# A change to a kernel

A Trainium2 kernel in raw Bass. Each change is traced through the code before it is run; then its result is given, and at the end why.

## The inputs

From the reference program:

~~~python
kernel_name = 'mk_seq_postln_d1_jaxref_r8_99d7b2'
~~~

The reference program's inputs, by name, type and shape:

~~~text
L0_attn_x: float32 [32, 256, 128]
L0_attn_qkv_w: float32 [384, 128]
L0_attn_qkv_b: float32 [384]
L0_attn_proj_w: float32 [128, 128]
L0_attn_proj_b: float32 [128]
L0_ffn_ln1_w: float32 [128]
L0_ffn_c_attn_w: float32 [128, 384]
L0_ffn_c_proj_w: float32 [128, 128]
L0_ffn_ln2_w: float32 [128]
L0_ffn_router_w: float32 [128, 8]
L0_ffn_w1: float32 [128, 2048]
L0_ffn_w2: float32 [2048, 128]
~~~

## The kernel

This version passes the check below. Parts that the changes do not touch are left out, as marked.

~~~python
import numpy as np
import concourse.bass as bass
from concourse import mybir
from contextlib import ExitStack
C = 128
SEQ, T = 32, 256
H, HD = 16, 8
E, F = 8, 256
P = 128
QUADS, J = 4, 4
PAIR = 2 * T
PAIRS = SEQ * T // PAIR
TILES = PAIR // P
NF = E * F // P
DATA = 3 * 32
ROWS = DATA + H
MSCALE = 64.0
MASKED = 60000.0
DIAG = 1024.0
EPS = 1e-5
SCALE = HD ** -0.5
class Ring:
    def __init__(self, slots, base):
        self.slots, self.base, self.used = slots, base, 0
    def next(self):
        i = self.used
        self.used += 1
        return i % self.slots, self.base + (i + 1)
    def freed(self, i):
        return self.base + (i + 3)
class Turn:
    def __init__(self, i, off):
        self.i, self.off = i, off
    def __call__(self, per, k):
        return self.i * per + (self.off * per + k + 1)
    def raw(self, per, k):
        return self.i * per + (self.off * per + k)
    def index(self):
        return self.i + self.off if self.off else self.i
def merge(*lists):
    keyed = []
    for n, steps in enumerate(lists):
        keyed += [((k + 0.5) / len(steps), n, k, s) for k, s in enumerate(steps)]
    return [x[3] for x in sorted(keyed, key=lambda x: x[:3])]
def turn_steps():
    def maxima(s, b):
        return [(s, "max", b, q, qt) for q in range(QUADS) for qt in range(2)] + [(s, "mt", b)]
    def weights(s, b):
        out = []
        for u in range(8):
            out.append((s, "exp", b, u))
            if u == 6:
                out.append((s, "uev", b, 0))
            if u >= 2:
                out.append((s, "pv", b, u - 2))
        return out + [(s, "pv", b, 6), (s, "pv", b, 7), (s, "uev", b, 1), (s, "ut", b, 0), (s, "ut", b, 1)]
    down = [("M", "down", g, t) for g in range(2) for t in range(TILES)]
    route = [("M", k) for k in ("ln", "z", "in", "logits", "route1", "e2", "route2")]
    up = [("M", "up", c) for c in range(NF // 2)]
    before_b = [("B", k) for k in ("ln", "z", "in", "qk", "v", "stow")] + [("B", "pack", c) for c in range(3)]
    return (
        merge(route + up, maxima("A", 0) + maxima("A", 1), before_b)
        + merge(weights("A", 0) + weights("A", 1), maxima("B", 0) + merge(weights("B", 0), maxima("B", 1)), down[:5])
        + merge([("A", "ot"), ("A", "proj"), ("A", "ln"), ("A", "out"), ("A0", "load"), ("A0", "in"), ("A0", "xpb"), ("A0", "qk"), ("A0", "split"), ("A0", "v"), ("A0", "stow")] + [("A0", "pack", c) for c in range(3)] + [],
                weights("B", 1), down[5:] + [("M", "ln2"), ("M", "out"), ("M", "store")])
        + [("B", "ot"), ("B", "proj"), ("B", "x12")]
    )
SECTIONS = [
    (0, 1, {"A0": 0, "W0": 0}),
    (1, 2, {"A0": 0, "A": -1, "W1": 0}),
    (2, 3, {"A0": 0, "A": -1, "B": -2, "W2": 0}),
    (3, PAIRS, {"A0": 0, "A": -1, "B": -2, "M": -3}),
    (PAIRS, PAIRS + 1, {"A": -1, "B": -2, "M": -3}),
    (PAIRS + 1, PAIRS + 2, {"B": -2, "M": -3}),
    (PAIRS + 2, PAIRS + 3, {"M": -3}),
]
def d_units(s, step, *args):
    if step == "max":
        return 1 if s == "B" and args[2] == 0 else 2
    if step == "qk":
        return 4 if s == "A0" else 2
    return int(step in ("in", "v", "mt", "ut", "ot", "proj", "logits", "down"))
def a_units(s, step, *args):
    return int(step in ("exp", "up"))
def sections():
    out = []
    for lo, hi, offs in SECTIONS:
        steps = []
        for x in turn_steps():
            if x[0] in offs:
                steps.append(x)
            if x == ("A0", "load") and "W0" in offs:
                steps.append(("W0", "load"))
            if x == ("A", "exp", 0, 3) and "W1" in offs:
                steps.append(("W1", "make"))
        if "W2" in offs:
            steps.insert(0, ("W2", "use"))
        d_at, a_at, nd, na = {}, {}, 0, 0
        for x in steps:
            d_at[x], a_at[x] = nd, na
            nd, na = nd + d_units(*x), na + a_units(*x)
        assert nd % 2 == 0 and na % 2 == 0
        out.append((lo, hi, offs, steps, d_at, a_at, nd, na))
    return out
PACKS = 16 * (3 + 3 * J)
def program(nc, x, w_a, b_cols, bv_row, proj_a, pb_row, ln1, w_b, proj_b, ln2, router, w1, w2,
            ident, rope, mask, ones_rows, out):
    f32, f16 = mybir.dt.float32, mybir.dt.float16
    ALU, ACT, AX = mybir.AluOpType, mybir.ActivationFunctionType, mybir.AxisListType
    x_v = x.rearrange("(n t p) c -> n p t c", t=TILES, p=P)
    out_v = out.rearrange("(n t p) c -> n p t c", t=TILES, p=P)
    ctx = ExitStack()
    with ctx:
        def sb(name, shape, dt=f32):
            return ctx.enter_context(nc.sbuf_tensor(name, shape, dt))
        def sem(name):
            return ctx.enter_context(nc.semaphore(name))
# ... lines 118 to 127 left out
        projs = {"A": sb("proj_as", [P, C]), "B": sb("proj_bs", [P, C])}
# ... lines 129 to 131 left out
        lnw = {"B": sb("ln1s", [P, 1]), "M": sb("ln2s", [P, 1])}
# ... lines 133 to 139 left out
        L = {}
        for s in "AB":
            L[s] = dict(
# ... lines 143 to 153 left out
                scratch=nc.dram_tensor(f"scratch{s}", [2, 2, P, PAIR], f16, kind="Internal").ap(),
# ... lines 155 to 179 left out
        turn_ = sb("turn_", [P, TILES])
        sel = sb("sel", [P, 2, TILES, E])
        rest = sb("rest", [P, TILES, E])
        diff = sb("diff", [P, TILES])
        ed = sb("ed", [P, TILES])
        den = sb("den", [P, TILES])
        wts = sb("wts", [P, 2, TILES])
        gsel = sb("gsel", [P, 2, TILES, E])
        gate = sb("gate", [P, TILES, E])
        d_ps = [ctx.enter_context(nc.psum_tensor(f"d_ps{i}", [P, 512], f32)) for i in range(2)]
        a_ps = [ctx.enter_context(nc.psum_tensor(f"a_ps{i}", [P, 1024], f32)) for i in range(2)]
        u_ps = {s: ctx.enter_context(nc.psum_tensor(f"u_ps{s}", [P, 2, T], f32)) for s in "AB"}
        loaded = sem("loaded")
        loaded_b = sem("loaded_b")
        rows_set = sem("rows_set")
        wait_carried = sem("wait_carried")
        consts = sem("consts")
        zeroed = sem("zeroed")
        split_w = sem("split_w")
        d_full, d_free = sem("d_full"), sem("d_free")
        a_full, a_free = sem("a_full"), sem("a_free")
        counted = []
        def csem(name, start=1):
            counted.append((sem(name), start))
            return counted[-1][0]
        x_loaded = csem("x_loaded")
        xpb_done = csem("xpb_done")
        split_done = csem("split_done")
        out_stored = csem("out_stored")
        out_done = csem("out_done")
        x1_done = csem("x1_done")
        S = {}
        for s in "AB":
            S[s] = {k: csem(f"{k}_{s}", 4 if k == "pv_done" else 1) for k in (
                "stored",
                "packed",
                "pv_done",
                "u_done",
            )}
            S[s]["mrows"] = [csem(f"mrows{b}_{s}") for b in range(2)]
        x12_done = csem("x12_done")
        masked = csem("masked")
        z_done = {s: csem(f"z_done{s}") for s in "BM"}
        stats_done = {k: csem(f"stats_done_{k}") for k in ("a", "b", "m", "o")}
        rstd_done = {k: csem(f"rstd_done_{k}") for k in ("a", "b", "m", "o")}
        diff_done, ed_done, gate_done = csem("diff_done"), csem("ed_done"), csem("gate_done")
        summed = csem("summed", 2)
        dve_link = {s: sem(f"dve_link_{s}") for s in ("A0", "A", "B", "M")}
        pool_link = {s: sem(f"pool_link_{s}") for s in ("A0", "A", "B", "M")}
        DVE_LINKS = {"A0": 1, "A": 5, "B": 9, "M": 18, "W0": 0, "W1": 0, "W2": 0}
        POOL_LINKS = {"A0": 4, "A": 1, "B": 1, "M": 18, "W0": 0, "W1": 0, "W2": 0}
        loads_a = ((wa_f, w_a), (idf[:, :], ident), (bcol[:, :], b_cols), (ropes[:, :, :], rope),
                   (bv[:, :], bv_row.partition_broadcast(P)), (pb[:, :], pb_row.partition_broadcast(P)),
                   (projs["A"][:, :], proj_a))
        loads_b = ((wb_f, w_b), (w1_f, w1), (rt_f, router), (masks[:, :], mask), (lnw["B"][:, :], ln1),
                   (projs["B"][:, :], proj_b), (lnw["M"][:, :], ln2), (w2s[:, :, :], w2))
        plan = sections()
        class Now:
            def __init__(self, i, section, base, links):
                lo, _, offs, _, self.d_at, self.a_at, nd, na = section
                self.turn = {s: Turn(i, o) for s, o in offs.items()}
                self.d = Ring(2, (i - lo) * nd + base[0] if isinstance(i, int) else i * nd + (base[0] - lo * nd))
                self.a = Ring(2, (i - lo) * na + base[1] if isinstance(i, int) else i * na + (base[1] - lo * na))
                self.first = "W0" in offs
                self.per, self.k = links, {s: 0 for s in offs}
            def d_done(self, *step, unit=0):
                return self.d.freed(self.d_at[step] + unit)
            def a_done(self, *step):
                return self.a.freed(self.a_at[step])
            def d_before(self):
                return self.d.base + 2
            def a_before(self):
                return self.a.base + 2
            def link(self, s):
                self.k[s] += 1
                return self.turn[s].raw(self.per[s], self.k[s])
            def end(self):
                for s, k in self.k.items():
                    assert self.per is None or k == self.per[s], (s, k, self.per[s])
        def walk(eng, do, links=None):
            base = [0, 0]
            for section in plan:
                lo, hi, _, steps, _, _, nd, na = section
                def turn(i):
                    now = Now(i, section, tuple(base), links)
                    for step in steps:
                        do(now, *step)
                    now.end()
                if hi - lo == 1:
                    turn(lo)
                else:
                    with eng.Fori(lo, hi) as i:
                        turn(i)
                base[0] += (hi - lo) * nd
                base[1] += (hi - lo) * na
        block = ctx.enter_context(nc.Block())
        @block.sync
        def _(sp):
            for dst, src in loads_a:
                sp.dma_start(dst, src).then_inc(loaded, 16)
            def constant_rows(n, s):
                sp.wait_ge(zeroed, n)
                sp.dma_start(L[s]["kz"][DATA:ROWS, :, :, :], ones_rows).then_inc(rows_set, 16)
            def do(now, stage, step, *args):
                t = now.turn[stage]
                s = "A" if stage == "A0" else stage
                if (stage, step) == ("A0", "load"):
                    sp.wait_ge(d_free, now.d_before())
                    sp.sem_inc(wait_carried, 1)
                    sp.wait_ge(xpb_done, t(1, 0))
                    sp.sem_inc(wait_carried, 1)
                    sp.dma_start(xin[:, :, :], x_v[t.index(), :, :, :]).then_inc(x_loaded, 16)
                    if now.first:
                        constant_rows(1, "A")
                if (stage, step) == ("W0", "load"):
                    for dst, src in loads_b:
                        sp.dma_start(dst, src).then_inc(loaded_b, 16)
                if (stage, step) == ("W1", "make"):
                    constant_rows(2, "B")
                if step == "stow":
                    B, Z = L[s], S[s]
                    sp.wait_ge(Z["packed"], t(PACKS, 0))
                    sp.sem_inc(wait_carried, 1)
                    for w in range(2):
                        if s == "A":
                            sp.wait_ge(split_done, t(2, w + 1))
                        else:
                            sp.wait_ge(d_free, now.d_done("B", "qk", unit=w))
                        sp.dma_start(B["scratch"][w].rearrange("h p n -> p h n"), B["qs"][:, w, :, :]).then_inc(Z["stored"], 16)
                if step == "pack":
                    c, = args
                    B, Z = L[s], S[s]
                    if c == 0:
                        sp.wait_ge(Z["pv_done"], t(16, 3))
                        sp.sem_inc(wait_carried, 1)
                        sp.wait_ge(Z["stored"], t(32, 32))
                    h_q, h_k = ((0, 0), (0, 1), (1, 0))[c]
                    sp.dma_start(B["qp"][32 * c:32 * c + 32, :, :],
                                 B["scratch"][0][h_q].rearrange("(q r) n -> r q n", q=QUADS)).then_inc(Z["packed"], 16)
                    for j in range(J):
                        r = 32 * c + HD * j
                        sp.dma_start(B["kz"][r:r + HD, :, j, :],
                                     B["scratch"][1][h_k].rearrange("(q j d) n -> j d q n", q=QUADS, j=J)[j]).then_inc(Z["packed"], 16)
                if step == "mt":
                    b, = args
                    sp.wait_ge(d_free, now.d_done(s, "mt", b))
                    sp.dma_start(L[s]["qp"][DATA:ROWS, :, b * T:(b + 1) * T],
                                 L[s]["mt"][:, b, :].unsqueeze(1).to_broadcast([H, QUADS, T])).then_inc(S[s]["mrows"][b], 16)
                if step == "store":
                    sp.wait_ge(out_done, t(1, 1))
                    sp.sem_inc(wait_carried, 1)
                    sp.dma_start(out_v[t.index(), :, :, :], yout[:, :, :]).then_inc(out_stored, 16)
            for q, start in counted[0::4]:
                sp.sem_inc(q, start)
            walk(sp, do)
            sp.wait_ge(out_stored, 1 + 16 * PAIRS)
        @block.gpsimd
        def _(pool):
# ... lines 338 to 342 left out
            pool.wait_ge(loaded, 16 * len(loads_a))
            def do(now, stage, step, *args):
                t = now.turn[stage]
                s = "A" if stage == "A0" else stage
# ... lines 347 to 355 left out
                def rsqrt(k, per_pair_credit=True):
                    pool.wait_ge(stats_done[k], t(1, 1))
                    pool.tensor_tensor(ve[k][:, :], mv[k][:, :, 1], epsc[:, :], ALU.add).then_inc(pool_link[stage], 1)
                    pool.wait_ge(pool_link[stage], now.link(stage))
                    pool.tensor_tensor(rstd[k][:, :], ve[k][:, :], halfc[:, :], ALU.pow).then_inc(rstd_done[k], 1)
# ... lines 361 to 368 left out
                        pool.tensor_tensor(L["A"]["qs"][:, w, 0, :], rot[:, 2 * w, :], rot[:, 2 * w + 1, :], ALU.add).then_inc(pool_link["A0"], 1)
# ... lines 370 to 372 left out
                        pool.tensor_tensor(L["A"]["qs"][:, w, 1, :], rot[:, 2 * w, :], L["A"]["qs"][:, w, 0, :], ALU.subtract).then_inc(split_done, 1)
# ... lines 374 to 381 left out
                if step == "x12":
                    pool.wait_ge(d_free, now.d_done("B", "proj"))
                    pool.tensor_tensor(x12[:, :, :], x2[:, :, :], x1r[:, :, :], ALU.add).then_inc(x12_done, 1)
                if (s, step) == ("B", "exp"):
                    b, u = args
                    kt = u % 2
                    pool.wait_ge(a_free, now.a_done("B", "exp", b, u))
                    pool.sem_inc(wait_carried, 1)
                    v = L["B"]["pt"][:, u % 4, :, kt * P:(kt + 1) * P]
                    pool.affine_select(out=v, in_=v, pattern=[[0, J], [1, P]], compare_op=ALU.is_ge, fill=0.0,
                                       base=0, channel_multiplier=-1).then_inc(masked, 1)
                if (s, step) == ("M", "down"):
                    g, tile = args
                    n = TILES * g + tile
                    pool.wait_ge(d_free, now.d_done("M", "down", g, tile))
                    if n == 0:
                        pool.wait_ge(out_done, t(1, 0))
                        pool.wait_ge(x12_done, t(1, 1))
                    tm = tmp[:, n % 2]
                    pool.tensor_tensor(part[:, :, :], tm[:, 0:2, :], tm[:, 2:4, :], ALU.add).then_inc(pool_link["M"], 1)
                    pool.wait_ge(pool_link["M"], now.link("M"))
                    pool.tensor_tensor(half[:, :], part[:, 0, :], part[:, 1, :], ALU.add).then_inc(pool_link["M"], 1)
                    pool.wait_ge(pool_link["M"], now.link("M"))
                    pool.tensor_tensor(acc[:, tile, :], half[:, :], x12[:, tile, :] if g == 0 else acc[:, tile, :], ALU.add).then_inc(summed, 1)
                    pool.wait_ge(summed, t(8, n + 2))
            walk(pool, do, POOL_LINKS)
        @block.scalar
        def _(act):
            for q, start in counted[2::4]:
                act.sem_inc(q, start)
            act.sem_inc(a_free, 2)
            def do(now, stage, step, *args):
                t = now.turn[stage]
                s = "A" if stage == "A0" else stage
                if step == "exp":
                    b, u = args
                    B, Z = L[s], S[s]
                    slot, count = now.a.next()
                    n = 8 * b + u
                    act.wait_ge(a_full, count)
                    act.wait_ge(Z["pv_done"], t(16, n))
                    if s == "B" and u % 2:
                        dst, src = B["pt"][:, u % 4, :, P:T], a_ps[slot][:, 0:J * P].rearrange("p (j n) -> p j n", j=J)
                    else:
                        dst, src = B["pt"][:, u % 4, :, :], a_ps[slot][:, :].rearrange("p (j n) -> p j n", j=J)
                    act.activation(dst, src, ACT.Exp, scale=SCALE).then_inc(a_free, 1)
                if step == "uev":
                    b, half_ = args
                    B, Z = L[s], S[s]
                    act.wait_ge(Z["pv_done"], t(16, 8 * b + 4 * half_ + 4 + 3))
                    act.wait_ge(d_free, now.d_done(s, "ut", 0, 1) if b else now.d_before())
                    act.activation(B["u"][:, 2 * half_:2 * half_ + 2, :], u_ps[s][:, :, :], ACT.Copy).then_inc(Z["u_done"], 1)
                if step == "e2":
                    act.wait_ge(diff_done, t(1, 1))
                    act.wait_ge(gate_done, t(1, 0))
                    act.activation(ed[:, :], diff[:, :], ACT.Exp).then_inc(ed_done, 1)
                if step == "up":
                    c, = args
                    slot, count = now.a.next()
                    act.wait_ge(a_full, count)
                    if c == 0:
                        act.wait_ge(d_free, now.d_before())
                    act.activation(hid[:, 2 * c:2 * c + 2, :], a_ps[slot][:, :].rearrange("p (c n) -> p c n", c=2), ACT.Gelu).then_inc(a_free, 1)
            walk(act, do)
        @block.tensor
        def _(pe):
# ... lines 448 to 451 left out
            def three(dst, wide, moving):
                for n, (a, b) in enumerate(((0, 0), (1, 0), (0, 1))):
                    last = pe.matmul(dst, wide(a), moving(b), start=n == 0, stop=n == 2)
                return last
            def turned(now, src):
                slot, count = now.d.next()
                pe.wait_ge(d_free, count)
                for i in range(TILES):
                    last = pe.transpose(d_ps[slot][:, i * P:(i + 1) * P], src[:, i, :], idf[:, :])
                last.then_inc(d_full, 1)
            def do(now, stage, step, *args):
                t = now.turn[stage]
                s = "A" if stage == "A0" else stage
                if stage == "W2":
                    pe.wait_ge(loaded_b, 16 * len(loads_b))
                    pe.wait_ge(rows_set, 32)
                    pe.wait_ge(consts, 7)
                    pe.wait_ge(split_w, 8)
                if step == "in":
                    if s == "A":
                        pe.wait_ge(x_loaded, t(16, 16))
                        turned(now, xin)
                    else:
                        pe.wait_ge(z_done[s], t(1, 1))
                        turned(now, zb if s == "B" else zm)
                if step in ("qk", "v"):
                    xs, w, n_t = (L["A"]["xs"], wa, 4) if s == "A" else (L["B"]["xs"], wb, 2)
                if step == "qk":
                    pe.wait_ge(d_free, now.d_done(stage, "in"))
                    for g in range(n_t):
                        slot, count = now.d.next()
                        pe.wait_ge(d_free, count)
                        three(d_ps[slot][:, :], lambda a: w[:, a, g, :], lambda b: xs[:, b, :]).then_inc(d_full, 1)
                if step == "v":
                    slot, count = now.d.next()
                    pe.wait_ge(d_free, count)
                    for i in range(TILES):
                        last = three(d_ps[slot][:, i * P:(i + 1) * P], lambda a: xs[:, a, i * P:(i + 1) * P],
                                     lambda b: w[:, b, n_t, :])
                    last.then_inc(d_full, 1)
                if step == "max":
                    b, q, qt = args
                    B = L[s]
                    if b == 0 and q == 0:
                        pe.wait_ge(S[s]["packed"], t(PACKS, PACKS))
                        pe.wait_ge(rows_set, 16 if s == "A" else 32)
                    at = b * T + qt * P
                    wide = B["qp"][0:DATA, q, at:at + P]
                    if s == "B" and qt == 0:
                        slot, count = now.d.next()
                        pe.wait_ge(d_free, count)
                        pe.matmul(d_ps[slot][:, :], wide, B["kz"][0:DATA, q, :, b * T:b * T + P], start=True, stop=False)
                        pe.matmul(d_ps[slot][:, :], big[:, :], masks[:, :].unsqueeze(1).to_broadcast([P, J, P]),
                                  start=False, stop=True).then_inc(d_full, 1)
                    else:
                        for h in range(2):
                            slot, count = now.d.next()
                            pe.wait_ge(d_free, count)
                            last = pe.matmul(d_ps[slot][:, :], wide, B["kz"][0:DATA, q, 2 * h:2 * h + 2, b * T:(b + 1) * T],
                                             start=True, stop=s == "A")
                            if s == "B":
                                last = pe.matmul(d_ps[slot][:, :].rearrange("p (j n) -> p j n", j=2)[:, :, P:T], big[:, :],
                                                 masks[:, :].unsqueeze(1).to_broadcast([P, 2, P]), start=False, stop=True)
                            last.then_inc(d_full, 1)
                if step == "mt":
                    b, = args
                    pe.wait_ge(d_free, now.d_done(s, "max", b, QUADS - 1, 1, unit=1))
                    slot, count = now.d.next()
                    pe.wait_ge(d_free, count)
                    for qt in range(2):
                        last = pe.transpose(d_ps[slot][0:H, qt * P:(qt + 1) * P], L[s]["mx"][:, b, qt, :], idf[:, :])
                    last.then_inc(d_full, 1)
                if step == "exp":
                    b, u = args
                    B = L[s]
                    q, kt = u // 2, u % 2
                    if u == 0:
                        pe.wait_ge(S[s]["mrows"][b], t(16, 16))
                    slot, count = now.a.next()
                    pe.wait_ge(a_free, count)
                    first = P if s == "B" and kt else 0
                    n = T - first
                    for j in range(J):
                        last = pe.matmul(a_ps[slot][:, j * n:(j + 1) * n], B["kz"][0:ROWS, q, j, b * T + kt * P:b * T + (kt + 1) * P],
                                         B["qp"][0:ROWS, q, b * T + first:(b + 1) * T], start=True, stop=True)
                    last.then_inc(a_full, 1)
                if step == "pv":
                    b, u = args
                    B, Z = L[s], S[s]
                    q, kt = u // 2, u % 2
                    if b == 0 and u == 0:
                        pe.wait_ge(d_free, now.d_before() if s == "A" else now.d_done("B", "v"))
                    if s == "A":
                        pe.wait_ge(a_free, now.a_done("A", "exp", b, u))
                    else:
                        pe.wait_ge(masked, t(16, 8 * b + u + 1))
                    if u % 4 == 0:
                        pe.wait_ge(Z["u_done"], t(4, 2 * b + u // 4))
                    first = P if s == "B" and kt else 0
                    for j in range(J):
                        last = pe.matmul(u_ps[s][32 * j:32 * j + 32, q % 2, first:T], B["v"][:, 2 * b + kt, J * q + j, :],
                                         B["pt"][:, u % 4, j, first:T], start=kt == 0, stop=kt == 1)
                    last.then_inc(Z["pv_done"], 1)
                if step == "ut":
                    b, qt = args
                    pe.wait_ge(S[s]["u_done"], t(4, 2 * b + 2))
                    slot, count = now.d.next()
                    pe.wait_ge(d_free, count)
                    for q in range(QUADS):
                        last = pe.transpose(d_ps[slot][:, q * P:(q + 1) * P], L[s]["u"][:, q, qt * P:(qt + 1) * P], idf[:, :])
                    last.then_inc(d_full, 1)
                if step == "ot":
                    pe.wait_ge(d_free, now.d_done(s, "ut", 1, 1))
                    turned(now, L[s]["o"])
                if step == "proj":
                    pe.wait_ge(d_free, now.d_done(s, "ot"))
                    slot, count = now.d.next()
                    pe.wait_ge(d_free, count)
                    for i in range(TILES):
                        last = pe.matmul(d_ps[slot][:, i * P:(i + 1) * P], L[s]["ot"][:, i * P:(i + 1) * P], projs[s][:, :],
                                         start=True, stop=True)
                    last.then_inc(d_full, 1)
                if step == "logits":
                    pe.wait_ge(d_free, now.d_done("M", "in"))
                    slot, count = now.d.next()
                    pe.wait_ge(d_free, count)
                    for i in range(TILES):
                        last = three(d_ps[slot][:, i * E:(i + 1) * E], lambda a: xsm[:, a, i * P:(i + 1) * P], lambda b: rts[:, b, :])
                    last.then_inc(d_full, 1)
                if step == "up":
                    c, = args
                    if c == 0:
                        pe.wait_ge(d_free, now.d_done("M", "in"))
                    slot, count = now.a.next()
                    pe.wait_ge(a_free, count)
                    for k in range(2):
                        f = 2 * c + k
                        last = three(a_ps[slot][:, k * PAIR:(k + 1) * PAIR], lambda a: w1s[:, a, f * P:(f + 1) * P], lambda b: xsm[:, b, :])
                    last.then_inc(a_full, 1)
                if step == "down":
                    g, tile = args
                    if tile == 0:
                        pe.wait_ge(a_free, now.a_done("M", "up", 4 * g + 3))
                    slot, count = now.d.next()
                    pe.wait_ge(d_free, count)
                    for e in range(4):
                        for k in range(2):
                            f = 2 * (4 * g + e) + k
                            last = pe.matmul(d_ps[slot][:, e * C:(e + 1) * C], hid[:, f, tile * P:(tile + 1) * P], w2s[:, f, :],
                                             start=k == 0, stop=k == 1)
                    last.then_inc(d_full, 1)
            walk(pe, do)
        @block.vector
        def _(dve):
            dve.sem_inc(d_free, 2)
            dve.memset(L["A"]["kz"][:, :, :, :], 0.0).then_inc(zeroed, 1)
            dve.wait_ge(loaded, 16 * len(loads_a))
            def split(f, highs, lows, k):
                dve.tensor_copy(highs, f).then_inc(split_w, 1)
                dve.wait_ge(split_w, 2 * k - 1)
                dve.tensor_tensor(lows, f, highs, ALU.subtract).then_inc(split_w, 1)
            split(wa_f, wa[:, 0, :, :], wa[:, 1, :, :], 1)
            dve.wait_ge(consts, 2)
            def ring(now):
                slot, count = now.d.next()
                dve.wait_ge(d_full, count)
                return d_ps[slot]
            def do(now, stage, step, *args):
                t = now.turn[stage]
# ... lines 621 to 629 left out
                def stats_of(k, src):
                    for i in range(TILES):
                        last = dve.bn_stats(stats[k][:, i, :], src[:, i, :])
                    last.then_inc(link, 1)
                    dve.wait_ge(link, now.link(stage))
                    dve.sem_inc(wait_carried, 1)
                    for i in range(TILES):
                        last = dve.bn_aggr(mv[k][:, i, :], stats[k][:, i, :])
                    last.then_inc(stats_done[k], 1)
                def normalised(k, dst, src, done):
                    dve.wait_ge(rstd_done[k], t(1, 1))
                    for i in range(TILES):
                        last = dve.tensor_scalar(dst[:, i, :], src[:, i, :], mv[k][:, i, 0:1], rstd[k][:, i:i + 1], ALU.subtract, ALU.mult)
                    last.then_inc(done, 1)
                if step == "in":
                    xs = xsm if s == "M" else L[s]["xs"]
                    if s == "M":
                        dve.wait_ge(a_free, now.a_before())
                    ps = ring(now)
                    if s == "A":
                        dve.tensor_copy(xs[:, 0, :], ps[:, :]).then_inc(link, 1)
                        dve.wait_ge(link, now.link(stage))
                        dve.tensor_tensor(xs[:, 1, :], ps[:, :], xs[:, 0, :], ALU.subtract).then_inc(d_free, 1)
                    else:
                        dve.tensor_scalar(xs[:, 0, :], ps[:, :], lnw[s][:, 0:1], None, ALU.mult).then_inc(link, 1)
                        dve.wait_ge(link, now.link(stage))
# ... lines 656 to 663 left out
                if (s, step) == ("B", "qk"):
                    dve.wait_ge(S["B"]["stored"], t(32, 0))
                    for g in range(2):
                        ps = ring(now)
                        qs = L["B"]["qs"]
                        dve.tensor_copy(qs[:, g, 0, :], ps[:, :]).then_inc(link, 1)
                        dve.wait_ge(link, now.link(stage))
                        dve.tensor_tensor(qs[:, g, 1, :], ps[:, :], qs[:, g, 0, :], ALU.subtract).then_inc(d_free, 1)
                if step == "v":
                    dve.wait_ge(S[s]["pv_done"], t(16, 3))
                    ps = ring(now)
                    v = L[s]["v"]
                    for i in range(TILES):
                        src = ps[:, i * P:(i + 1) * P].rearrange("p (h d) -> p h d", d=HD)
                        if s == "A":
                            last = dve.tensor_tensor(v[:, i, :, 0:HD], src, bv[:, :].rearrange("p (h d) -> p h d", d=HD), ALU.add)
                        else:
                            last = dve.tensor_copy(v[:, i, :, 0:HD], src)
                    last.then_inc(d_free, 1)
                if step == "max":
                    b, q, qt = args
                    mx = L[s]["mx"]
                    if s == "B" and qt == 0:
# ... lines 687 to 693 left out
                if step == "mt":
# ... lines 695 to 697 left out
                    ps = ring(now)
                    dve.tensor_scalar(L[s]["mt"][:, b, :], ps[0:H, 0:T], -1.0 / MSCALE, None, ALU.mult).then_inc(d_free, 1)
                if step == "ut":
                    b, qt = args
                    B = L[s]
# ... lines 703 to 708 left out
                if step == "ot":
                    ps = ring(now)
                    dve.tensor_copy(L[s]["ot"], ps[:, :]).then_inc(d_free, 1)
                if step == "proj":
                    if s == "A":
# ... lines 714 to 720 left out
                if (s, step) == ("A", "ln"):
                    dve.wait_ge(d_free, now.d_done("A", "proj"))
                    stats_of("a", ya)
                if (s, step) == ("A", "out"):
# ... lines 725 to 742 left out
                def wide(ap):
                    return ap.unsqueeze(2).to_broadcast([P, TILES, E])
                def choose(n, src):
                    dve.tensor_reduce(best[:, n, :], src, AX.X, ALU.max).then_inc(link, 1)
                    dve.wait_ge(link, now.link(stage))
                    dve.tensor_tensor(eq[:, :, :], src, wide(best[:, n, :]), ALU.is_ge).then_inc(link, 1)
                    dve.wait_ge(link, now.link(stage))
                    dve.tensor_tensor(eq[:, :, :], eq[:, :, :], order[:, :, :], ALU.mult).then_inc(link, 1)
                    dve.wait_ge(link, now.link(stage))
                    dve.tensor_reduce(turn_[:, :], eq[:, :, :], AX.X, ALU.max).then_inc(link, 1)
                    dve.wait_ge(link, now.link(stage))
                    dve.tensor_tensor(sel[:, n, :, :], eq[:, :, :], wide(turn_[:, :]), ALU.is_equal).then_inc(link, 1)
                    dve.wait_ge(link, now.link(stage))
                if step == "route1":
                    dve.wait_ge(d_free, now.d_done("M", "logits"))
                    choose(0, lg[:, :, :])
                    dve.scalar_tensor_tensor(rest[:, :, :], sel[:, 0, :, :], -3.0e38, lg[:, :, :], ALU.mult, ALU.add).then_inc(link, 1)
# ... lines 760 to 789 left out
_INS = ["x", "w_a", "b_cols", "bv_row", "proj_a", "pb_row", "ln1", "w_b", "proj_b", "ln2", "router", "w1", "w2",
# ... lines 791 to 805 left out
def kernel(L0_attn_x, L0_attn_qkv_w, L0_attn_qkv_b, L0_attn_proj_w, L0_attn_proj_b, L0_ffn_ln1_w,
# ... lines 807 to 830 left out
    args = [nc.dram_tensor(f"in_{k}", arrays[k].shape, mybir.dt.from_np(arrays[k].dtype), kind="ExternalInput").ap() for k in _INS]
    out = nc.dram_tensor("out_0", (SEQ * T, C), mybir.dt.float32, kind="ExternalOutput").ap()
# ... lines 833 to 836 left out
~~~

## The check

Each version is built for the chip and then run in the instruction-level simulator with its race detector on. The run must end, and the outputs must be finite and agree with the reference within bounds. A version can fail by a data race, a semaphore race, a deadlock, NaN or inf, wrong values, a read of memory that it has not written, or a refusal by the build. The simulator fills memory that was never written with NaN and refuses most reads of bytes that still belong to an earlier tile.

## Change 1, to the kernel above

~~~diff
--- before.py
+++ after.py
@@ -18,16 +18,17 @@
 MASKED = 60000.0
 DIAG = 1024.0
 EPS = 1e-5
+D_SLOTS, A_SLOTS = 3, 2
 SCALE = HD ** -0.5
 class Ring:
-    def __init__(self, slots, base):
-        self.slots, self.base, self.used = slots, base, 0
+    def __init__(self, slots, first, base):
+        self.slots, self.first, self.base, self.used = slots, first, base, 0
     def next(self):
         i = self.used
         self.used += 1
-        return i % self.slots, self.base + (i + 1)
+        return (self.first + i) % self.slots, self.base + (i + 1)
     def freed(self, i):
-        return self.base + (i + 3)
+        return self.base + (i + 1 + self.slots)
 class Turn:
     def __init__(self, i, off):
         self.i, self.off = i, off
@@ -49,11 +50,9 @@
         out = []
         for u in range(8):
             out.append((s, "exp", b, u))
-            if u == 6:
-                out.append((s, "uev", b, 0))
-            if u >= 2:
-                out.append((s, "pv", b, u - 2))
-        return out + [(s, "pv", b, 6), (s, "pv", b, 7), (s, "uev", b, 1), (s, "ut", b, 0), (s, "ut", b, 1)]
+            if u >= 3 and u % 2:
+                out += [(s, "pv", b, (u - 3) // 2), (s, "uev", b, (u - 3) // 2)]
+        return out + [(s, "pv", b, 3), (s, "uev", b, 3), (s, "ut", b, 0), (s, "ut", b, 1)]
     down = [("M", "down", g, t) for g in range(2) for t in range(TILES)]
     route = [("M", k) for k in ("ln", "z", "in", "logits", "route1", "e2", "route2")]
     up = [("M", "up", c) for c in range(NF // 2)]
@@ -62,7 +61,7 @@
         merge(route + up, maxima("A", 0) + maxima("A", 1), before_b)
         + merge(weights("A", 0) + weights("A", 1), maxima("B", 0) + merge(weights("B", 0), maxima("B", 1)), down[:5])
         + merge([("A", "ot"), ("A", "proj"), ("A", "ln"), ("A", "out"), ("A0", "load"), ("A0", "in"), ("A0", "xpb"), ("A0", "qk"), ("A0", "split"), ("A0", "v"), ("A0", "stow")] + [("A0", "pack", c) for c in range(3)] + [],
-                weights("B", 1), down[5:] + [("M", "ln2"), ("M", "out"), ("M", "store")])
+                weights("B", 1), down[5:] + [("M", "ln2"), ("M", "out"), ("M", "store"), ("M", "pad")])
         + [("B", "ot"), ("B", "proj"), ("B", "x12")]
     )
 SECTIONS = [
@@ -79,7 +78,7 @@
         return 1 if s == "B" and args[2] == 0 else 2
     if step == "qk":
         return 4 if s == "A0" else 2
-    return int(step in ("in", "v", "mt", "ut", "ot", "proj", "logits", "down"))
+    return int(step in ("pad", "in", "v", "mt", "ut", "ot", "proj", "logits", "down"))
 def a_units(s, step, *args):
     return int(step in ("exp", "up"))
 def sections():
@@ -99,7 +98,7 @@
         for x in steps:
             d_at[x], a_at[x] = nd, na
             nd, na = nd + d_units(*x), na + a_units(*x)
-        assert nd % 2 == 0 and na % 2 == 0
+        assert hi - lo == 1 or nd % D_SLOTS == 0 and na % A_SLOTS == 0
         out.append((lo, hi, offs, steps, d_at, a_at, nd, na))
     return out
 PACKS = 16 * (3 + 3 * J)
@@ -186,9 +185,10 @@
         wts = sb("wts", [P, 2, TILES])
         gsel = sb("gsel", [P, 2, TILES, E])
         gate = sb("gate", [P, TILES, E])
-        d_ps = [ctx.enter_context(nc.psum_tensor(f"d_ps{i}", [P, 512], f32)) for i in range(2)]
-        a_ps = [ctx.enter_context(nc.psum_tensor(f"a_ps{i}", [P, 1024], f32)) for i in range(2)]
-        u_ps = {s: ctx.enter_context(nc.psum_tensor(f"u_ps{s}", [P, 2, T], f32)) for s in "AB"}
+        d_ps = [ctx.enter_context(nc.psum_tensor(f"d_ps{i}", [P, 512], f32)) for i in range(D_SLOTS)]
+        a_ps = [ctx.enter_context(nc.psum_tensor(f"a_ps{i}", [P, 1024], f32)) for i in range(A_SLOTS)]
+        u_bank = ctx.enter_context(nc.psum_tensor("u_bank", [P, 2, T], f32))
+        u_ps = {"A": u_bank[:, 0, :], "B": u_bank[:, 1, :]}
         loaded = sem("loaded")
         loaded_b = sem("loaded_b")
         rows_set = sem("rows_set")
@@ -238,8 +238,8 @@
             def __init__(self, i, section, base, links):
                 lo, _, offs, _, self.d_at, self.a_at, nd, na = section
                 self.turn = {s: Turn(i, o) for s, o in offs.items()}
-                self.d = Ring(2, (i - lo) * nd + base[0] if isinstance(i, int) else i * nd + (base[0] - lo * nd))
-                self.a = Ring(2, (i - lo) * na + base[1] if isinstance(i, int) else i * na + (base[1] - lo * na))
+                self.d = Ring(D_SLOTS, base[0] % D_SLOTS, (i - lo) * nd + base[0] if isinstance(i, int) else i * nd + (base[0] - lo * nd))
+                self.a = Ring(A_SLOTS, base[1] % A_SLOTS, (i - lo) * na + base[1] if isinstance(i, int) else i * na + (base[1] - lo * na))
                 self.first = "W0" in offs
                 self.per, self.k = links, {s: 0 for s in offs}
             def d_done(self, *step, unit=0):
@@ -247,9 +247,9 @@
             def a_done(self, *step):
                 return self.a.freed(self.a_at[step])
             def d_before(self):
-                return self.d.base + 2
+                return self.d.base + D_SLOTS
             def a_before(self):
-                return self.a.base + 2
+                return self.a.base + A_SLOTS
             def link(self, s):
                 self.k[s] += 1
                 return self.turn[s].raw(self.per[s], self.k[s])
@@ -409,7 +409,7 @@
         def _(act):
             for q, start in counted[2::4]:
                 act.sem_inc(q, start)
-            act.sem_inc(a_free, 2)
+            act.sem_inc(a_free, A_SLOTS)
             def do(now, stage, step, *args):
                 t = now.turn[stage]
                 s = "A" if stage == "A0" else stage
@@ -426,11 +426,11 @@
                         dst, src = B["pt"][:, u % 4, :, :], a_ps[slot][:, :].rearrange("p (j n) -> p j n", j=J)
                     act.activation(dst, src, ACT.Exp, scale=SCALE).then_inc(a_free, 1)
                 if step == "uev":
-                    b, half_ = args
+                    b, q = args
                     B, Z = L[s], S[s]
-                    act.wait_ge(Z["pv_done"], t(16, 8 * b + 4 * half_ + 4 + 3))
+                    act.wait_ge(Z["pv_done"], t(16, 8 * b + 2 * q + 2 + 3))
                     act.wait_ge(d_free, now.d_done(s, "ut", 0, 1) if b else now.d_before())
-                    act.activation(B["u"][:, 2 * half_:2 * half_ + 2, :], u_ps[s][:, :, :], ACT.Copy).then_inc(Z["u_done"], 1)
+                    act.activation(B["u"][:, q, :], u_ps[s], ACT.Copy).then_inc(Z["u_done"], 1)
                 if step == "e2":
                     act.wait_ge(diff_done, t(1, 1))
                     act.wait_ge(gate_done, t(1, 0))
@@ -462,6 +462,10 @@
             def do(now, stage, step, *args):
                 t = now.turn[stage]
                 s = "A" if stage == "A0" else stage
+                if step == "pad":
+                    slot, count = now.d.next()
+                    pe.wait_ge(d_free, count)
+                    pe.sem_inc(d_full, 1)
                 if stage == "W2":
                     pe.wait_ge(loaded_b, 16 * len(loads_b))
                     pe.wait_ge(rows_set, 32)
@@ -536,25 +540,25 @@
                                          B["qp"][0:ROWS, q, b * T + first:(b + 1) * T], start=True, stop=True)
                     last.then_inc(a_full, 1)
                 if step == "pv":
-                    b, u = args
+                    b, q = args
                     B, Z = L[s], S[s]
-                    q, kt = u // 2, u % 2
-                    if b == 0 and u == 0:
+                    if b == 0 and q == 0:
                         pe.wait_ge(d_free, now.d_before() if s == "A" else now.d_done("B", "v"))
-                    if s == "A":
-                        pe.wait_ge(a_free, now.a_done("A", "exp", b, u))
-                    else:
-                        pe.wait_ge(masked, t(16, 8 * b + u + 1))
-                    if u % 4 == 0:
-                        pe.wait_ge(Z["u_done"], t(4, 2 * b + u // 4))
-                    first = P if s == "B" and kt else 0
-                    for j in range(J):
-                        last = pe.matmul(u_ps[s][32 * j:32 * j + 32, q % 2, first:T], B["v"][:, 2 * b + kt, J * q + j, :],
-                                         B["pt"][:, u % 4, j, first:T], start=kt == 0, stop=kt == 1)
-                    last.then_inc(Z["pv_done"], 1)
+                    pe.wait_ge(Z["u_done"], t(8, 4 * b + q))
+                    for kt in range(2):
+                        u = 2 * q + kt
+                        if s == "A":
+                            pe.wait_ge(a_free, now.a_done("A", "exp", b, u))
+                        else:
+                            pe.wait_ge(masked, t(16, 8 * b + u + 1))
+                        first = P if s == "B" and kt else 0
+                        for j in range(J):
+                            last = pe.matmul(u_ps[s][32 * j:32 * j + 32, first:T], B["v"][:, 2 * b + kt, J * q + j, :],
+                                             B["pt"][:, u % 4, j, first:T], start=kt == 0, stop=kt == 1)
+                        last.then_inc(Z["pv_done"], 1)
                 if step == "ut":
                     b, qt = args
-                    pe.wait_ge(S[s]["u_done"], t(4, 2 * b + 2))
+                    pe.wait_ge(S[s]["u_done"], t(8, 4 * b + 4))
                     slot, count = now.d.next()
                     pe.wait_ge(d_free, count)
                     for q in range(QUADS):
@@ -603,7 +607,7 @@
             walk(pe, do)
         @block.vector
         def _(dve):
-            dve.sem_inc(d_free, 2)
+            dve.sem_inc(d_free, D_SLOTS)
             dve.memset(L["A"]["kz"][:, :, :, :], 0.0).then_inc(zeroed, 1)
             dve.wait_ge(loaded, 16 * len(loads_a))
             def split(f, highs, lows, k):
@@ -641,6 +645,9 @@
                     for i in range(TILES):
                         last = dve.tensor_scalar(dst[:, i, :], src[:, i, :], mv[k][:, i, 0:1], rstd[k][:, i:i + 1], ALU.subtract, ALU.mult)
                     last.then_inc(done, 1)
+                if step == "pad":
+                    ring(now)
+                    dve.sem_inc(d_free, 1)
                 if step == "in":
                     xs = xsm if s == "M" else L[s]["xs"]
                     if s == "M":
~~~

### Trace

1. The hunks in the diff's order.
 - Constants and `Ring`: `D_SLOTS, A_SLOTS = 3, 2`; the slot becomes `(first + i) % slots`, and `freed` becomes `base + i + 1 + slots`.
 - `weights`: one `pv` and one `uev` per quad, each pv covering both kt.
 - `turn_steps`, `d_units`: a new ("M","pad") that takes one d unit.
 - `sections`: the parity assert applies only to looped sections.
 - PSUM: d_ps goes 2 to 3, a_ps stays at 2, and u_ps becomes two halves of one `u_bank`.
 - `Now`, `d_before`, `a_before` and the initial credits follow the constants.
 - ACT `uev`: one quad, with new pv_done counts.
 - PE: pad step, regrouped pv, u_done counts of 8 per turn.
 - DVE: pad step.

2. PSUM space. d_ps is 3 x 512 fp32 = 3 banks. a_ps is 2 x 1024 fp32 = 4 banks. u_bank is 2 x 256 fp32 = 2048 bytes = 1 bank. The sum is 8 of 8, as 2 + 4 + 2 was before. It fits, and A and B now share one bank for u.

3. Ring arithmetic. Is use i of d matched with the release of use i-3? Credits start at 3. Use i waits for base+i+1, which means i-2 releases, so use i-3 is freed. `freed(i)` = i+4 is credit 3 plus i+1 releases. The a ring keeps i+3. Both are consistent.

4. The looped section. Does nd divide by 3?
 - A0: in 1, qk 4, v 1 = 6.
 - A: 16 maxima x 2 = 32, mt 2, ut 4, ot 1, proj 1 = 40.
 - B: in 1, qk 2, v 1, maxima 2 x 4 x (1+2) = 24, mt 2, ut 4, ot 1, proj 1 = 36.
 - M: in 1, logits 1, down 8 (TILES = 512/128 = 4), pad 1 = 11.
 The total is 93 = 31 x 3. na = 16 + 16 + 8 = 40, which is even. The assert holds, and `base % D_SLOTS` starts each section at the right slot.

5. Counts of pv and uev. pv_done starts at 4. `uev` q = 0 waits for t(16, 5) = 16i+6, which is credit 4 plus 2 pv increments. For b=1, q=3 it waits for 16i+20, which is credit 4 plus 16. exp n waits for 16i+n+1, so pv n-4 is done; exp 4 follows pv 0 in the list. u_done starts at 1: pv q waits for 8i+4b+q+1, hence the preceding uev, and ut waits for all four of its b. Within one stream the single u buffer is handed back and forth correctly.

6. Accumulation bits. Can the `start` of one stream clear the other's open group in the shared bank? The Trainium skill's PSUM page says the first matmul clears bits over the whole bank in the written quadrants. Each pv step now issues kt=0 for all four j, then kt=1 for all four, with no other stream's matmul between on the PE. Each j is its own 32-partition quadrant. No group is open when the other stream starts, and stored data of the other half is not cleared. This closes.

7. Bank sharing across engines. Does anything order PE's pv of B against ACT's `uev` of A? Before the change these were in different banks. The earliest turn that holds both A and B is turn 2, section (2, 3).
 The second merge has weights A with 36 items, beside 9 maxima plus merge(18, 9) = 36 items, so they alternate index by index with A first. In weights A, pv(0,3) is index 14 and uev(0,3) is index 15. In the other list, W_k sits at 9 + k + floor((k+1)/2): exp B u=0 at 9, u=1 at 11, u=3 at 14, pv B(0,0) at 15. The common order is therefore pv A(0,3), exp B(0,3), uev A(0,3), pv B(0,0).

8. The waits around that spot. pv B(0,0) on PE waits on `now.d_done("B", "v")`, on u_done of B at 8i+1, and on `masked` for u=0 and u=1. These masks follow ACT's exps at 9 and 11, both earlier in ACT's queue than uev A(0,3) at 15. None requires uev A(0,3) to be finished. u_done of A is not waited on here.
 From the other side, uev A(0,3) waits for pv_done of A and for d_before, a credit count reached before this turn's uses are released. Neither says anything of pv B.
 So `act.activation(B["u"][:, q, :], u_ps[s], ACT.Copy)` reads columns 0 to 255 of the bank while PE may write columns 256 to 511 of the same bank, on the same four quadrants.

9. Does disjoint column range save it? The Trainium skill's PSUM page says TensorE writing and ScalarE reading one bank and quadrant at once raises PSUM_COLLISION, disjoint columns included. The pair is unordered, so this is a bank conflict. ACT also has exp B(0,3) in front of uev A, and PE goes to pv B right after that exp's matmuls, so the two streams work closely together in time. Similar pairs repeat: uev B(0,0) is at list index 17, and A's pv(1,0) is at index 22 with waits on A's semaphores only.

10. The pad. What does PE's increment follow? The third merge puts pad at 6.5/7 = 0.929, after B's ut(1,0) at 16.5/18 = 0.917 and before ut(1,1) at 0.972. PE waits for d_free of a use three back, then `pe.sem_inc(d_full, 1)`. The preceding ut's d_full increment is on its last transpose, and nothing waits for its completion. The same PSUM page says a sequencer-only increment waits only for dispatch of earlier work. If `sem_inc` is of that kind, DVE's wait for ut(1,0) can be met by pad's increment. `dve.sem_inc(d_free, 1)` has the same weakness against the prior evacuation. That is a possible semaphore race, but it needs M and so comes first in turn 3.

11. Deadlock. Every engine walks one step list and each new wait refers to earlier items: pv waits on exps 2q and 2q+1, which precede it, and uev follows its pv. No cycle appears. New operands are a 2-D PSUM slice into ACT and PE outputs at partitions 32j, both legal. The `u` allocation is left out, but its indexing by quad and T matches ut's reads.

12. Weighing. The counts, bits and space hold. The shared u bank leaves A's evacuation and B's pv (and the reverse) unordered from turn 2 on, before the pad is ever reached in turn 3. The forecast is a PSUM bank conflict reported as a data race, with the pad's semaphore race as the second candidate.

Verdict before the run: it fails with a data race (chance of passing: 10 in 100).

### Result

The version failed with a data race.

~~~text
PsumBankConflict: PSUM bank conflict (core 0): Activation READ(u_bank) and the earlier PE WRITE(u_bank) both use PSUM bank 7, partitions 0-31, and nothing orders them: the earlier instruction is PE instruction #419 and engine Activation is only synchronized with PE instructions through #414.
Prior Instruction I-2615 :  PE Matmult wait:S[masked]>=3 out=[dt.float32@u_bank_set+384:[[512, 32], [1, 128]]] in=[dt.float32@ptB_set+1152:[[4096, 128], [1, 128]], dt.float32@vB_set+512:[[2048, 128], [1, 32]]] start_tensor_calc=False stop_tensor_calc=True tile_size=(128, 32) tile_position=(0, 0) 
Current Instruction I-1266 : ACT Activation wait:S[d_free]>=55 out=[dt.float32@uA_set+768:[[1024, 128], [1, 256]]] in=[dt.float32@u_bank_set:[[512, 128], [1, 256]], 0, 1, 0] func=ActivationFunctionType.Copy  update:S[u_done_A]++1
~~~

## Trying a fix

Steps 7 to 9 found it. `masked>=3` and column 384 are pv B(0,0), kt=1; `d_free>=55` and `uA_set+768` are uev A(0,3), with base 6 + 46. Both engines need list-order waits across streams. Step 10's pad increments likewise need earlier completions.

~~~diff
--- before.py
+++ after.py
@@ -242,4 +242,5 @@
                 self.a = Ring(A_SLOTS, base[1] % A_SLOTS, (i - lo) * na + base[1] if isinstance(i, int) else i * na + (base[1] - lo * na))
                 self.first = "W0" in offs
+                self.seen = {(s, k): 0 for s in "AB" for k in ("pv", "uev")}
                 self.per, self.k = links, {s: 0 for s in offs}
             def d_done(self, *step, unit=0):
@@ -265,4 +266,6 @@
                     for step in steps:
                         do(now, *step)
+                        if step[:2] in now.seen:
+                            now.seen[step[:2]] += 1
                     now.end()
                 if hi - lo == 1:
@@ -429,5 +432,7 @@
                     b, q = args
                     B, Z = L[s], S[s]
-                    act.wait_ge(Z["pv_done"], t(16, 8 * b + 2 * q + 2 + 3))
+                    for o in "AB":
+                        if o in now.turn:
+                            act.wait_ge(S[o]["pv_done"], now.turn[o](16, 2 * now.seen[o, "pv"] + 3))
                     act.wait_ge(d_free, now.d_done(s, "ut", 0, 1) if b else now.d_before())
                     act.activation(B["u"][:, q, :], u_ps[s], ACT.Copy).then_inc(Z["u_done"], 1)
@@ -466,4 +471,5 @@
                     slot, count = now.d.next()
                     pe.wait_ge(d_free, count)
+                    pe.wait_ge(d_full, now.d.base + (now.d.used - 1))
                     pe.sem_inc(d_full, 1)
                 if stage == "W2":
@@ -545,5 +551,7 @@
                     if b == 0 and q == 0:
                         pe.wait_ge(d_free, now.d_before() if s == "A" else now.d_done("B", "v"))
-                    pe.wait_ge(Z["u_done"], t(8, 4 * b + q))
+                    for o in "AB":
+                        if o in now.turn:
+                            pe.wait_ge(S[o]["u_done"], now.turn[o](8, now.seen[o, "uev"]))
                     for kt in range(2):
                         u = 2 * q + kt
@@ -648,4 +656,5 @@
                 if step == "pad":
                     ring(now)
+                    dve.wait_ge(d_free, now.d.base + (now.d.used - 1 + D_SLOTS))
                     dve.sem_inc(d_free, 1)
                 if step == "in":
~~~

Every pv follows all earlier uevs in the list, and every uev all earlier pvs, so the shared bank changes hands in one order. The waits name only earlier items, so no cycle arises; own-stream counts stay 8i+4b+q+1 and 16i+8b+2q+6. The pad waits count exactly the earlier fills and releases. The main risk is another semaphore or data fault in turn 3 or later, especially in left-out lines; PSUM space remains eight banks. Chance of passing: 77 in 100.

The patched version passed the check.

The run confirms the patch as a whole; the patched version was not run on a chip. The patch cures the conflict by ordering each `pv` and `uev` against the other stream's earlier accesses to the bank. It keeps the third `d_ps` slot, but gives up overlap of one stream's `pv` with the other's `uev`. Separate banks would also cure it, at the price of `D_SLOTS` back at 2. No run tested the pad hunks alone.

## Why change 1 failed

The deciding rule is in the Trainium skill's PSUM page and in the message: accesses by two engines to one bank and quadrant must be ordered, even at disjoint columns.

Before change 1, `u_ps` of A and of B were separate tensors in separate banks. Each stream's `pv_done` and `u_done` then sufficed, since PE and ACT met in a bank of `u_ps` only over one stream's data.

On a chip, an overlap raises PSUM_COLLISION and can corrupt the read, so harm is possible there too.

The trace in hindsight. The forecast before the first run was right. Steps 7 and 8 decided it.

Step 9 is false at "A's pv(1,0) is at index 22 with waits on A's semaphores only". That pv also waits on the shared `a_free` for exp A(1,1), at index 19. That is behind uev B(0,0), index 17, on strict-FIFO ACT, so this pair is ordered. An unordered one is uev B(0,2), index 29, against pv A(1,2), index 30: its exps end at index 25, uev A(1,1) is at index 27, and the slot waits of the exps before it on PE reach only exp B(0,7), index 26.

The pad race of step 10 was never reported: the failing run gave only the bank conflict of turn 2, and pad first occurs in turn 3. The patched version keeps `("M", "pad")` and makes each of its increments wait for the earlier ones. No run shows whether the check would have refused it without those waits.

To carry over. When two PSUM buffers are packed into different columns of one bank on the same quadrants, check each engine's accesses to either buffer against the other engine's accesses to the other buffer. Follow every wait, shared counters included, through the engine queues.
